# A change to a kernel

A Trainium2 kernel in Tile for eight cores. Each change is traced through the code before it is run; then its result is given, and at the end why.

## The inputs

From the reference program:

~~~python
kernel_name = 'mk_sandwich_d1_jaxref_r4_2019e7'
~~~

The reference program's inputs, by name, type and shape, before any split over the cores:

~~~text
L0_attn_x: bfloat16 [4, 1024, 512]
L0_attn_w_qkv: bfloat16 [1536, 512]
L0_attn_b_qkv: bfloat16 [1536]
L0_attn_w_out: bfloat16 [512, 512]
L0_attn_b_out: bfloat16 [512]
L0_ffn_router_weight: bfloat16 [8, 512]
L0_ffn_gate_up_proj: bfloat16 [8, 704, 512]
L0_ffn_down_proj: bfloat16 [8, 512, 352]
L0_ffn_sh_gate_w: bfloat16 [1408, 512]
L0_ffn_sh_up_w: bfloat16 [1408, 512]
L0_ffn_sh_down_w: bfloat16 [512, 1408]
L0_ffn_shared_gate_w: bfloat16 [1, 512]
~~~

## The kernel

This version passes the check below.

~~~python
import math
import ml_dtypes
import numpy as np
from concourse import bass, mybir
from concourse.libnrt import PhysicalAddress, get_dma_mask_from_physical, logical_to_physical_core_id
ALL = ("core_a", "core_b", "hbm")
BF = mybir.dt.bfloat16
HF = mybir.dt.float16
F32 = mybir.dt.float32
U32 = mybir.dt.uint32
I32 = mybir.dt.int32
ACT = mybir.ActivationFunctionType
ALU = mybir.AluOpType
AX = mybir.AxisListType
RG = [list(range(8))]
EPS = 1e-5
NT = 15
ROW = 514
FAR = 1 << 20
def input_shard_spec():
    return {
        "L0_attn_x": (("core_a", "core_b"), "hbm", None),
        "L0_ffn_gate_up_proj": (ALL, None, None),
        "L0_ffn_down_proj": (ALL, None, None),
        "L0_ffn_sh_gate_w": (ALL, None),
        "L0_ffn_sh_up_w": (ALL, None),
        "L0_ffn_sh_down_w": (ALL, None),
    }
def _consts():
    n_h = 16
    start = 2.0 ** (-(2.0 ** (-(math.log2(n_h) - 3))))
    slope = np.array([start ** (i + 1) for i in range(n_h)], dtype=np.float64)
    lam = np.exp(-slope)
    pos = np.arange(128, dtype=np.float64)
    diff = pos[None, :] - pos[:, None]
    mask = np.zeros((128, 4, 4, 128))
    qdec = np.zeros((128, 4, 128))
    lamn = np.zeros((128, 4, 4, 32))
    kdec = np.zeros((128, 16))
    for g in range(4):
        for j in range(4):
            h = 4 * g + j
            mask[:, j, g, :] = np.where(diff >= 0, lam[h] ** np.maximum(diff, 0), 0.0)
            qdec[32 * j : 32 * j + 32, g, :] = lam[h] ** (pos + 1.0)
            kdec[:, h] = lam[h] ** (127.0 - pos)
            for n in range(4):
                lamn[32 * j : 32 * j + 32, n, g, :] = lam[h] ** (128.0 * n)
    hf = np.float16
    ident_h = np.eye(128).astype(hf)
    upper = (pos[:, None] < pos[None, :]).astype(hf)
    ones_h = np.ones((128, 128), hf)
    hfc = np.concatenate(
        [ident_h, qdec.reshape(128, 512).astype(hf), upper, ones_h, mask.reshape(128, 2048).astype(hf)], axis=1
    )
    bfc = np.eye(128).astype(ml_dtypes.bfloat16)
    odd = np.zeros((128, 8))
    odd[:, 1::2] = 1.0
    iota8 = np.tile(np.arange(8.0), (128, 1))
    e = np.arange(8)
    tri = np.tile(((e[None, :] < e[:, None]) * 128.0).reshape(1, 64), (128, 1))
    thr = np.tile(np.arange(4) * 128.0, (128, 1))
    jv = np.tile(np.arange(16.0) * 128.0, (128, 1))
    fc = np.concatenate([lamn.reshape(128, 512), kdec, odd, iota8, tri, thr, jv], axis=1).astype(np.float32)
    pair = (np.arange(2)[None, :, None] * 512 + np.arange(4)[None, None, :] * 128 + np.arange(128)[:, None, None])
    pair = pair.reshape(128, 8).astype(np.uint32)
    init = np.zeros((128, ROW // 2), np.uint32)
    init[:, ROW // 2 - 1] = FAR
    return hfc, bfc, fc, pair, init
def kernel(tc, ins, outs):
    nc = tc.nc
    PE = mybir.EngineType.PE
    out = outs[0]
    x = ins["L0_attn_x"]
    hfc_np, bfc_np, fc_np, pair_np, init_np = _consts()
    hfc_d = nc.inline_tensor(hfc_np, name="hfc")
    bfc_d = nc.inline_tensor(bfc_np, name="bfc")
    fc_d = nc.inline_tensor(fc_np, name="fc")
    pair_d = nc.inline_tensor(pair_np, name="pairc")
    init_d = nc.inline_tensor(init_np, name="initc")
    hS = nc.dram_tensor("hS", [NT * 128, ROW], HF)
    yD = nc.dram_tensor("yD", [1024, 512], BF)
    with (
        tc.sbuf_pool(name="per", bufs=1) as per,
        tc.sbuf_pool(name="wk", bufs=2) as wk,
        tc.psum_pool(name="ps", bufs=4) as ps,
    ):
        att_cm = tc.sbuf_pool(name="att", bufs=1)
        att = att_cm.__enter__()
        pid = nc.vector.partition_id()
        def psum(shape, dt, name):
            return ps.tile(shape, dt, tag="ps", name=name)
        def psum2(shape, dt, name):
            return ps.tile(shape, dt, tag="sc", name=name)
        order = tc.manual_schedule()
        order.__enter__()
        xs = per.tile([128, 4, 512], BF, name="xs")
        xv = x[:, :, :].rearrange("a (t p) h -> p (a t) h", p=128)
        nc.sync.dma_start(out=xs[:, 0:1], in_=xv[:, 0:1])
        nc.scalar.dma_start(out=xs[:, 1:2], in_=xv[:, 1:2])
        nc.sync.dma_start(out=xs[:, 2:4], in_=xv[:, 2:4])
        hfc = per.tile([128, 2944], HF, name="hfc_s")
        nc.sync.dma_start(out=hfc[:, 0:128], in_=hfc_d[:, 0:128])
        b12 = att.tile([12, 128], BF, name="b12")
        nc.scalar.dma_start(out=b12[:], in_=ins["L0_attn_b_qkv"][:].rearrange("(a b) -> a b", a=12))
        bfc = per.tile([128, 128], BF, name="bfc_s")
        nc.scalar.dma_start(out=bfc[:], in_=bfc_d[:, :])
        wqkv = per.tile([128, 4, 1536], BF, tag="wqkv", name="wqkv")
        for part in (1, 2, 0):
            sl = slice(part * 512, part * 512 + 512)
            nc.sync.dma_start_transpose(out=wqkv[:, :, sl], in_=ins["L0_attn_w_qkv"][sl, :])
        vbias = att.tile([128, 512], BF, name="vbias")
        nc.sync.dma_start(out=vbias[:], in_=ins["L0_attn_b_qkv"][1024:1536].unsqueeze(0).broadcast_to([128, 512]))
        fc = per.tile([128, 512 + 16 + 8 + 8 + 64 + 4 + 16], F32, name="fc_s")
        nc.sync.dma_start(out=fc[:], in_=fc_d[:, :])
        m_gu = att.tile([128, 4, 2, 176], BF, name="m_gu")
        nc.sync.dma_start_transpose(out=m_gu[:, :, 0, :], in_=ins["L0_ffn_sh_gate_w"][:, :])
        nc.sync.dma_start_transpose(out=m_gu[:, :, 1, :], in_=ins["L0_ffn_sh_up_w"][:, :])
        m_egu = att.tile([128, 4, 704], BF, name="m_egu")
        nc.sync.dma_start_transpose(out=m_egu[:], in_=ins["L0_ffn_gate_up_proj"][0, :, :])
        nc.sync.dma_start(out=hfc[:, 896:2944], in_=hfc_d[:, 896:2944])
        m_sd = per.tile([128, 11, 64], BF, name="m_sd")
        nc.sync.dma_start_transpose(out=m_sd[:], in_=ins["L0_ffn_sh_down_w"][:, :])
        wout = att.tile([128, 4, 512], BF, name="wout")
        nc.sync.dma_start_transpose(out=wout[:], in_=ins["L0_attn_w_out"][:, :])
        nc.sync.dma_start(out=hfc[:, 128:896], in_=hfc_d[:, 128:896])
        ednat = att.tile([128, 4, 352], BF, name="ednat")
        nc.sync.dma_start(
            out=ednat[:], in_=ins["L0_ffn_down_proj"][0, :, :].rearrange("(a p) i -> p a i", p=128)
        )
        rwn = att.tile([9, 512], BF, name="rwn")
        nc.sync.dma_start(out=rwn[0:8, :], in_=ins["L0_ffn_router_weight"][:, :])
        nc.sync.dma_start(out=rwn[8:9, :], in_=ins["L0_ffn_shared_gate_w"][:, :])
        obias = att.tile([1, 512], BF, name="obias")
        nc.sync.dma_start(out=obias[:], in_=ins["L0_attn_b_out"][:].rearrange("(a b) -> a b", a=1))
        pairt = per.tile([128, 8], U32, name="pairt")
        nc.sync.dma_start(out=pairt[:], in_=pair_d[:, :])
        initt = att.tile([128, ROW // 2], U32, name="initt")
        nc.sync.dma_start(out=initt[:], in_=init_d[:, :])
        nc.sync.dma_start(
            out=hS[:, :].rearrange("(j p) r -> p j r", p=128),
            in_=initt[:].bitcast(HF).unsqueeze(1).broadcast_to([128, NT, ROW]),
        )
        ident = hfc[:, 0:128]
        qdec = hfc[:, 128:640].rearrange("p (g c) -> p g c", g=4)
        upper = hfc[:, 640:768]
        ones_h = hfc[:, 768:896]
        mask = hfc[:, 896:2944].rearrange("p (a b) -> p a b", a=4)
        lamn = fc[:, 0:512]
        kdec = fc[:, 512:528]
        oddt = fc[:, 528:536]
        iota8 = fc[:, 536:544]
        tri = fc[:, 544:608].rearrange("p (a b) -> p a b", a=8)
        thr = fc[:, 608:612]
        jv = fc[:, 612:628]
        neghalf = per.tile([128, 4], F32, name="neghalf")
        nc.gpsimd.memset(neghalf[:], -0.5)
        ones = per.tile([1, 128], BF, name="ones")
        nc.gpsimd.memset(ones[:], 1.0)
        bd = att.tile([128, 4, 4, 128], HF, name="bd")
        nc.gpsimd.memset(bd[:], 0.0)
        sloc = att.tile([128, 5, 128], F32, name="sloc")
        nc.gpsimd.memset(sloc[:, 0, :], 0.0)
        nc.scalar.activation(sloc[:, 4, 0:1], sloc[:, 0, 0:1], ACT.Silu)
        warm = psum([128, 512], F32, "warm")
        for _ in range(10):
            nc.tensor.matmul(warm[:], bd[:, 0, 0, :], bd[:, 0].rearrange("p g f -> p (g f)"), start=True, stop=True)
        a_gu = per.tile([128, 8, 8, 176], BF, name="a_gu")
        a_egu = per.tile([128, 8, 4, 704], BF, name="a_egu")
        a_ed = per.tile([128, 8, 3, 512], BF, name="a_ed")
        a_st = per.tile([128, 8, 128], HF, name="a_st")
        m_ed = att.tile([128, 3, 512], BF, name="m_ed")
        m_st = per.tile([128, 128], HF, name="m_st")
        def rstd_of(var, rstd, k):
            ve = wk.tile([128, k], F32, tag=f"ve{k}", name="ve")
            nc.vector.tensor_scalar_add(ve[:], var, EPS)
            nc.gpsimd.tensor_tensor(out=rstd, in0=ve[:], in1=neghalf[:, 0:k], op=ALU.pow)
        def stats(src, mv):
            st = wk.tile([128, 6], F32, tag="st", name="st", bufs=4)
            nc.vector.bn_stats(out=st[:], in_=src)
            nc.vector.bn_aggr(out=mv, in_=st[:])
        u = per.tile([128, 4, 512], HF, name="u")
        sh2 = per.tile([128, 4], F32, name="sh2")
        hT = per.tile([128, 4, 512], HF, name="hT")
        rw_s = per.tile([128, 4, 16], BF, name="rw_s")
        sig = per.tile([128, 4], F32, name="sig")
        w12 = per.tile([128, 2, 4], F32, name="w12")
        posu = per.tile([128, 2, 4], U32, name="posu")
        ej = per.tile([1, 16], I32, name="ej")
        if True:
            zk = att.tile([128, 2 * 4 * ROW], HF, tag="zk", name="zk")
            zT = zk[:, 0:2048].rearrange("p (a b) -> p a b", a=4)
            kd = zk[:, 2048:4096].rearrange("p (a b) -> p a b", a=4)
            mv1 = att.tile([128, 4, 2], F32, name="mv1")
            rs1 = att.tile([128, 4], F32, name="rs1")
            zs = []
            def znorm(t):
                z = wk.tile([128, 512], HF, tag="z", name="z", bufs=4)
                nc.vector.tensor_scalar(
                    out=z[:], in0=xs[:, t, :], scalar1=mv1[:, t, 0:1], scalar2=rs1[:, t : t + 1],
                    op0=ALU.subtract, op1=ALU.mult,
                )
                zs.append(z)
            stats(xs[:, 0, :], mv1[:, 0, :])
            stats(xs[:, 1, :], mv1[:, 1, :])
            rstd_of(mv1[:, 0:2, 1], rs1[:, 0:2], 2)
            stats(xs[:, 2, :], mv1[:, 2, :])
            stats(xs[:, 3, :], mv1[:, 3, :])
            rstd_of(mv1[:, 2:4, 1], rs1[:, 2:4], 2)
            for t in range(4):
                znorm(t)
            cc_cm = tc.collective(
                replica_groups=RG,
                shared_outs=[a_gu[:], a_egu[:], a_ed[:], a_st[:], m_gu[:], m_egu[:], m_sd[:]],
                sems=4,
            )
            cc = cc_cm.__enter__()
            sems = cc.sems
            def bcast(k, dst, src, pattern, cc=cc, sems=sems):
                inc = cc.remote_dma_broadcast_einops(dst, src, remote_sem=sems[k], repeat=pattern)
                cc.wait_inc(sems[k], inc, acquire=[dst])
            bt = psum2([128, 12], BF, "bt")
            nc.tensor.transpose(bt[:], b12[:], bfc[0:12, 0:12])
            bcol = att.tile([128, 12], F32, name="bcol")
            nc.scalar.copy(bcol[:], bt[:])
            for t in range(4):
                tp = psum([128, 4, 128], HF, "tp")
                for hc in range(4):
                    nc.tensor.transpose(tp[:, hc, :], zs[t][:, hc * 128 : hc * 128 + 128], ident)
                if t < 3:
                    nc.scalar.copy(zT[:, :, t * 128 : t * 128 + 128], tp[:])
                else:
                    nc.vector.tensor_copy(zT[:, :, t * 128 : t * 128 + 128], tp[:])
            qT = att.tile([128, 4, 512], HF, name="qT")
            qdT = att.tile([128, 4, 512], HF, name="qdT")
            kT = att.tile([128, 4, 512], HF, name="kT")
            vv = att.tile([128, 4, 512], HF, name="vv")
            for g in range(4):
                pk = psum2([128, 512], F32, "pk")
                for hc in range(4):
                    nc.tensor.matmul(
                        pk[:], wqkv[:, hc, 512 + g * 128 : 640 + g * 128], zT[:, hc, :], start=hc == 0, stop=hc == 3
                    )
                nc.scalar.activation(kT[:, g, :], pk[:], ACT.Identity, bias=bcol[:, 4 + g : 5 + g])
            def vproj(t):
                pv = psum([128, 512], F32, "pv")
                for hc in range(4):
                    nc.tensor.matmul(
                        pv[:], zT[:, hc, t * 128 : t * 128 + 128], wqkv[:, hc, 1024:1536], start=hc == 0, stop=hc == 3
                    )
                nc.vector.tensor_tensor(out=vv[:, t, :], in0=pv[:], in1=vbias[:], op=ALU.add)
            def kdecay(n):
                tk = psum2([128, 16, 32], HF, "tk")
                for g in range(4):
                    nc.tensor.transpose(
                        tk[:, 4 * g : 4 * g + 4, :].rearrange("p a b -> p (a b)"), kT[:, g, n * 128 : n * 128 + 128], ident
                    )
                nc.vector.tensor_tensor(
                    out=kd[:, n, :].rearrange("p (h d) -> p h d", h=16),
                    in0=tk[:],
                    in1=kdec.unsqueeze(2).broadcast_to([128, 16, 32]),
                    op=ALU.mult,
                )
            def qproj(g, half):
                ts = slice(half * 256, half * 256 + 256)
                pq = psum([128, 256], F32, "pq")
                for hc in range(4):
                    nc.tensor.matmul(
                        pq[:], wqkv[:, hc, g * 128 : g * 128 + 128], zT[:, hc, ts], start=hc == 0, stop=hc == 3
                    )
                nc.scalar.activation(qT[:, g, ts], pq[:], ACT.Identity, bias=bcol[:, g : g + 1])
            def qdecay(half):
                ts = slice(half * 256, half * 256 + 256)
                for g in range(4):
                    nc.vector.tensor_tensor(
                        out=qdT[:, g, ts].rearrange("p (n c) -> p n c", n=2),
                        in0=qT[:, g, ts].rearrange("p (n c) -> p n c", n=2),
                        in1=qdec[:, g : g + 1, :].broadcast_to([128, 2, 128]),
                        op=ALU.mult,
                    )
            vproj(0)
            for t in range(1, 4):
                kdecay(t - 1)
                vproj(t)
            kdecay(3)
            qproj(0, 0)
            qproj(1, 0)
            up = psum2([128, 4, 4, 32], F32, "up")
            for n in range(4):
                for h in range(16):
                    hs = slice(h * 32, h * 32 + 32)
                    j = h % 4
                    nc.tensor.matmul(
                        up[32 * j : 32 * j + 32, n, h // 4, :], kd[:, n, hs], vv[:, n, hs], start=True, stop=True
                    )
            qproj(2, 0)
            qproj(3, 0)
            nc.vector.tensor_copy(sloc[:, 1, :], up[:, 0].rearrange("p g d -> p (g d)"))
            for n in range(1, 4):
                tmp = wk.tile([128, 128], F32, tag="stmp", name="stmp")
                nc.vector.tensor_mul(tmp[:], sloc[:, n, :], lamn[:, 128:256])
                nc.vector.tensor_add(sloc[:, n + 1, :], tmp[:], up[:, n].rearrange("p g d -> p (g d)"))
            nc.vector.tensor_copy(m_st[:], sloc[:, 4, :])
            bcast(1, a_st[:], m_st[:], "R p f -> S p R f")
            bcast(0, a_gu[:], m_gu[:].rearrange("p a b k -> p (a b) k"), "R p a k -> S p a R k")
            bcast(2, a_egu[:], m_egu[:], "R p a k -> S p R a k")
            par = att.tile([128, 1], F32, name="par")
            nc.vector.tensor_copy(par[:], oddt[:, bass.ds(pid, 1)])
            lamp = att.tile([128, 512], HF, name="lamp")
            nc.scalar.activation(lamp[:], lamn, ACT.Copy, scale=par[:])
            mvo = att.tile([128, 4, 2], F32, name="mvo")
            r2 = att.tile([128, 4], F32, name="r2")
            mvu = att.tile([128, 4, 2], F32, name="mvu")
            r3 = att.tile([128, 4], F32, name="r3")
            sTms, oaccs, aTs, pos_ = {}, {}, {}, {}
            def scores(n):
                cs = slice(n * 128, n * 128 + 128)
                if n < 2:
                    sTm = sTms[n] = att.tile([128, 4, 512], HF, name=f"sTm{n}")
                else:
                    if n == 2:
                        sTms["late"] = per.tile([128, 2, 4, 512], HF, tag="wqkv", name="sTm_late")
                    sTm = sTms[n] = sTms["late"][:, n - 2]
                sc = [psum2([128, 4, 128], F32, f"sc{j}") for j in range(4)]
                for j in range(4):
                    rw = slice(32 * j, 32 * j + 32)
                    for g in range(4):
                        nc.tensor.matmul(sc[j][:, g, :], kT[rw, g, cs], qT[rw, g, cs], start=True, stop=True)
                for j in range(4):
                    src = sc[j][:].rearrange("p g c -> p (g c)")
                    if True:
                        raw = att.tile([128, 512], HF, tag="raw", name="raw", bufs=2)
                        nc.scalar.copy(raw[:], src)
                        nc.vector.tensor_tensor(out=sTm[:, j, :], in0=raw[:], in1=mask[:, j, :], op=ALU.mult)
            def intra(n):
                oacc = oaccs[n] = psum([128, 4, 128], F32, "oacc")
                for j in (0, 1, 2, 3):
                    for g in range(4):
                        h = 4 * g + j
                        nc.tensor.matmul(
                            oacc[32 * j : 32 * j + 32, g, :],
                            vv[:, n, h * 32 : h * 32 + 32],
                            sTms[n][:, j, g * 128 : g * 128 + 128],
                            start=g == 0, stop=False, skip_group_check=True,
                        )
            def states():
                carry = att.tile([128, 4, 128], HF, name="carry")
                nc.vector.tensor_tensor(
                    out=carry[:], in0=a_st[:, bass.ds(pid & 6, 1), :].broadcast_to([128, 4, 128]),
                    in1=lamp[:].rearrange("p (n f) -> p n f", n=4), op=ALU.mult,
                )
                for j in range(4):
                    rw = slice(32 * j, 32 * j + 32)
                    nc.vector.tensor_tensor(
                        out=bd[rw].rearrange("p n g f -> p (n g) f")[:, :, 32 * j : 32 * j + 32],
                        in0=carry[rw].rearrange("p n (g d) -> p (n g) d", g=4),
                        in1=sloc[rw, 0:4].rearrange("p n (g d) -> p (n g) d", g=4),
                        op=ALU.add,
                    )
            def inter(n):
                cs = slice(n * 128, n * 128 + 128)
                for g in range(4):
                    nc.tensor.matmul(
                        oaccs[n][:, g, :], bd[:, n, g, :], qdT[:, g, cs], start=False, stop=g == 3, skip_group_check=True
                    )
                aT = aTs[n] = att.tile([128, 4, 128], HF, tag="aT", name="aT", bufs=2)
                nc.scalar.copy(aT[:], oaccs[n][:])
            def proj(t):
                po = pos_[t] = psum([128, 512], F32, "po")
                nc.tensor.matmul(po[:], ones[:], obias[:], start=True, stop=False)
                for g in range(4):
                    nc.tensor.matmul(po[:], aTs[t][:, g, :], wout[:, g, :], start=False, stop=g == 3)
                stats(po[:], mvo[:, t, :])
                rstd_of(mvo[:, t, 1:2], r2[:, t : t + 1], 1)
            def resid(t):
                nc.vector.scalar_tensor_tensor(
                    out=u[:, t, :], in0=pos_[t][:], scalar=r2[:, t : t + 1], in1=xs[:, t, :], op0=ALU.mult, op1=ALU.add
                )
                stats(u[:, t, :], mvu[:, t, :])
                rstd_of(mvu[:, t, 1:2], r3[:, t : t + 1], 1)
            nms = {}
            def norm(t):
                nm = wk.tile([128, 1], F32, tag="nm", name="nm")
                nc.vector.scalar_tensor_tensor(
                    out=nm[:], in0=mvu[:, t, 0:1], scalar=-1.0, in1=r3[:, t : t + 1], op0=ALU.mult, op1=ALU.mult
                )
                nc.scalar.activation(
                    hrow[:, 0, t, 0:512], u[:, t, :], ACT.Identity, bias=nm[:], scale=r3[:, t : t + 1]
                )
                nc.vector.scalar_tensor_tensor(
                    out=sh2[:, t : t + 1], in0=mvo[:, t, 0:1], scalar=-1.0, in1=r2[:, t : t + 1],
                    op0=ALU.mult, op1=ALU.mult,
                )
                nc.gpsimd.tensor_copy(hrow[:, 1, t, 0:512], hrow[:, 0, t, 0:512])
            def htrans(t):
                tp2 = psum([128, 4, 128], HF, "tp2")
                for hc in range(4):
                    nc.tensor.transpose(tp2[:, hc, :], hrow[:, 0, t, hc * 128 : hc * 128 + 128], ident)
                nc.scalar.copy(hT[:, :, t * 128 : t * 128 + 128], tp2[:])
            gv = a_gu[:].rearrange("p a r k -> p a (r k)")
            acts = []
            def shared_gu(half, lo, hi):
                if not acts:
                    acts.append(per.tile([128, 11, 512], BF, tag="wqkv", name="act"))
                act = acts[0]
                ts = slice(half * 256, half * 256 + 256)
                for b in range(lo, hi):
                    bs = slice(b * 128, b * 128 + 128)
                    pg = psum2([128, 256], F32, "pg")
                    pu = psum2([128, 256], F32, "pu")
                    for hc in range(4):
                        nc.tensor.matmul(pg[:], gv[:, 2 * hc, bs], hT[:, hc, ts], start=hc == 0, stop=hc == 3)
                    for hc in range(4):
                        nc.tensor.matmul(pu[:], gv[:, 2 * hc + 1, bs], hT[:, hc, ts], start=hc == 0, stop=hc == 3)
                    sg = wk.tile([128, 256], BF, tag="sg", name="sg", bufs=2)
                    nc.scalar.activation(sg[:], pg[:], ACT.Silu)
                    nc.vector.tensor_mul(act[:, b, ts], pu[:], sg[:])
            def own_down():
                for b, lo in enumerate((0, 128, 224)):
                    td = psum([128, 4, 128], BF, "td")
                    for a in range(4):
                        nc.tensor.transpose(td[:, a, :], ednat[:, a, lo : lo + 128], bfc[:])
                    nc.scalar.copy(m_ed[:, b, :], td[:].rearrange("p a b -> p (a b)"))
                nc.gpsimd.memset(m_ed[0:32, 2, :], 0.0)
                rT = psum([128, 4, 16], BF, "rT")
                for hc in range(4):
                    nc.tensor.transpose(rT[:, hc, 0:9], rwn[:, hc * 128 : hc * 128 + 128], bfc[0:9, 0:9])
                nc.scalar.copy(rw_s[:, :, 0:9], rT[:, :, 0:9])
            hrow_t = att.tile([128, 2 * 4 * ROW], HF, tag="zk", name="hrow")
            hrow = hrow_t[:].rearrange("p (k t r) -> p k t r", k=2, t=4)
            nc.gpsimd.tensor_copy(
                hrow.rearrange("p k t r -> p (k t) r")[:, :, 512:514].bitcast(U32), pairt[:].unsqueeze(2)
            )
            scores(0)
            for g in range(4):
                qproj(g, 1)
            qdecay(0)
            scores(1)
            own_down()
            bcast(3, a_ed[:], m_ed[:], "R p a k -> S p R a k")
            intra(0)
            qdecay(1)
            states()
            scores(2)
            inter(0)
            intra(1)
            inter(1)
            proj(0)
            scores(3)
            proj(1)
            resid(0)
            intra(2)
            inter(2)
            proj(2)
            norm(0)
            resid(1)
            intra(3)
            inter(3)
            proj(3)
            htrans(0)
            norm(1)
            resid(2)
            htrans(1)
            norm(2)
            resid(3)
            shared_gu(0, 0, 2)
            htrans(2)
            norm(3)
            shared_gu(0, 2, 4)
            htrans(3)
            lg = psum([128, 4, 16], F32, "lg")
            for t in range(4):
                for hc in range(4):
                    nc.tensor.matmul(
                        lg[:, t, 0:9], hT[:, hc, t * 128 : t * 128 + 128], rw_s[:, hc, 0:9], start=hc == 0, stop=hc == 3
                    )
            ls = att.tile([128, 4, 16], F32, name="ls")
            nc.vector.tensor_copy(ls[:, :, 0:9], lg[:, :, 0:9])
            mx = att.tile([128, 4, 8], F32, name="mx")
            mi = att.tile([128, 4, 8], U32, name="mi")
            for t in range(4):
                nc.vector.max(out=mx[:, t, :], in_=ls[:, t, 0:8])
                nc.vector.max_index(out=mi[:, t, :], in_max=mx[:, t, :], in_values=ls[:, t, 0:8])
            mif = att.tile([128, 2, 4], F32, name="mif")
            nc.vector.tensor_copy(mif[:], mi[:, :, 0:2].rearrange("p t k -> p k t"))
            oh = att.tile([128, 2, 4, 8], F32, name="oh")
            nc.vector.tensor_tensor(
                out=oh[:].rearrange("p k t e -> p (k t) e"),
                in0=iota8.unsqueeze(1).broadcast_to([128, 8, 8]),
                in1=mif[:].rearrange("p k t -> p (k t)").unsqueeze(2).broadcast_to([128, 8, 8]),
                op=ALU.is_equal,
            )
            ms = att.tile([128, 4, 8], HF, name="ms")
            nc.vector.tensor_add(ms[:], oh[:, 0], oh[:, 1])
            shared_gu(0, 4, 6)
            rk = psum([128, 8, 8], F32, "rk")
            rkv = rk[:].rearrange("p a b -> p (a b)")
            msv = ms[:].rearrange("p a b -> p (a b)")
            tt = psum([128, 8], F32, "tt")
            for t in range(4):
                nc.tensor.matmul(tt[:], ones_h, ms[:, t, :], start=t == 0, stop=t == 3)
            nc.tensor.matmul(rkv[:, 0:32], upper, msv, start=True, stop=False, skip_group_check=True)
            for s in range(1, 4):
                nc.tensor.matmul(
                    rkv[:, 8 * s : 32], ones_h, msv[:, 0 : 32 - 8 * s], start=False, stop=s == 3, skip_group_check=True
                )
            cmp_ = att.tile([128, 8, 4], F32, name="cmp_")
            nc.vector.tensor_tensor(
                out=cmp_[:], in0=tt[:].unsqueeze(2).broadcast_to([128, 8, 4]),
                in1=thr.unsqueeze(1).broadcast_to([128, 8, 4]), op=ALU.is_gt,
            )
            ntl = att.tile([128, 8], F32, name="ntl")
            nc.vector.tensor_reduce(out=ntl[:], in_=cmp_[:], axis=AX.X, op=ALU.add)
            cs_ = att.tile([128, 8, 8], F32, name="cs_")
            nc.vector.tensor_tensor(out=cs_[:], in0=tri, in1=ntl[:].unsqueeze(1).broadcast_to([128, 8, 8]), op=ALU.mult)
            base = att.tile([128, 8], F32, name="base")
            nc.vector.tensor_reduce(out=base[:], in_=cs_[:], axis=AX.X, op=ALU.add)
            slot = att.tile([128, 4, 8], F32, name="slot")
            nc.vector.tensor_tensor(
                out=slot[:], in0=rk[:, 0:4, :], in1=base[:].unsqueeze(1).broadcast_to([128, 4, 8]), op=ALU.add
            )
            prod = att.tile([128, 2, 4, 8], F32, name="prod")
            nc.vector.tensor_tensor(
                out=prod[:].rearrange("p k t e -> p k (t e)"),
                in0=oh[:].rearrange("p k t e -> p k (t e)"),
                in1=slot[:].rearrange("p t e -> p (t e)").unsqueeze(1).broadcast_to([128, 2, 32]),
                op=ALU.mult,
            )
            posf = att.tile([128, 8], F32, name="posf")
            nc.vector.tensor_reduce(
                out=posf[:], in_=prod[:].rearrange("p k t e -> p (k t) e"), axis=AX.X, op=ALU.add
            )
            nc.vector.tensor_copy(posu[:].rearrange("p k t -> p (k t)"), posf[:])
            order.__exit__(None, None, None)
            scat = []
            for t in range(4):
                for k in range(2):
                    i = nc.gpsimd.indirect_dma_start(
                        out=hS[:, :],
                        out_offset=bass.IndirectOffsetOnAxis(ap=posu[:, k, t : t + 1], axis=0),
                        in_=hrow[:, k, t, :],
                        in_offset=None,
                    )
                    for p in scat:
                        tc.declare_no_dep(i.ins, p.ins, reason="slots are unique")
                    scat.append(i)
            shared_gu(0, 6, 11)
            ende = att.tile([1, 8], F32, name="ende")
            nc.vector.scalar_tensor_tensor(
                out=ende[:], in0=ntl[0:1], scalar=128.0, in1=base[0:1], op0=ALU.mult, op1=ALU.add
            )
            ecmp = att.tile([1, 16, 8], F32, name="ecmp")
            nc.vector.tensor_tensor(
                out=ecmp[:], in0=ende[:].unsqueeze(1).broadcast_to([1, 16, 8]),
                in1=jv[0:1].unsqueeze(2).broadcast_to([1, 16, 8]), op=ALU.is_le,
            )
            ejf = att.tile([1, 16], F32, name="ejf")
            nc.vector.tensor_reduce(out=ejf[:], in_=ecmp[:], axis=AX.X, op=ALU.add)
            nc.vector.tensor_scalar_min(ej[:], ejf[:], 7.0)
            dm = att.tile([128, 4], F32, name="dm")
            nc.vector.tensor_sub(dm[:], mx[:, :, 0], mx[:, :, 1])
            th = att.tile([128, 8], F32, name="th")
            nc.scalar.activation(th[:, 0:4], dm[:], ACT.Tanh, scale=0.5)
            nc.scalar.activation(th[:, 4:8], ls[:, :, 8], ACT.Tanh, scale=0.5)
            nc.vector.tensor_scalar(out=w12[:, 0], in0=th[:, 0:4], scalar1=0.5, scalar2=0.5, op0=ALU.mult, op1=ALU.add)
            nc.vector.tensor_scalar(out=w12[:, 1], in0=th[:, 0:4], scalar1=-0.5, scalar2=0.5, op0=ALU.mult, op1=ALU.add)
            nc.vector.tensor_scalar(out=sig[:], in0=th[:, 4:8], scalar1=0.5, scalar2=0.5, op0=ALU.mult, op1=ALU.add)
            shared_gu(1, 0, 11)
        cc_cm.__exit__(None, None, None)
        att_cm.__exit__(None, None, None)
        ffn_cm = tc.sbuf_pool(name="ffn", bufs=1, reuse_waits="tile")
        ffn = ffn_cm.__enter__()
        a_sd = ffn.tile([128, 11, 8, 64], BF, name="a_sd")
        if True:
            act = acts[0]
            dg = ffn.tile([128, 2, 4, 128], HF, name="dg")
            for k in range(2):
                for t in range(4):
                    nc.vector.tensor_scalar_mul(dg[:, k, t, :], ident, w12[:, k, t : t + 1])
            XT = ffn.tile([128, 4, NT * 128], HF, name="XT")
            ids = ffn.tile([128, NT, 2], HF, name="ids")
            tick = ffn.tile([1, 4], HF, name="tick")
            for q, (lo, hi) in enumerate(((0, 256), (256, 640), (640, 1280), (1280, 1920))):
                nc.sync.dma_start_transpose(out=XT[:, :, lo:hi], in_=hS[lo:hi, 0:512])
                if q == 1:
                    nc.sync.dma_start(out=ids[:], in_=hS[:, 512:514].rearrange("(j p) r -> p j r", p=128))
            _, evals = nc.values_load_multi_w_load_instructions(
                ej[0:1, 0:NT], engines=[PE], min_val=0, max_val=7,
                skip_runtime_bounds_check_because="ej counts experts and is clamped to 7",
            )
            ats = {}
            def gate_up(j):
                e = evals[j]
                eg = psum2([128, 352], F32, "eg")
                eu = psum2([128, 352], F32, "eu")
                for hc in range(4):
                    nc.tensor.matmul(
                        eg[:], XT[:, hc, j * 128 : j * 128 + 128], a_egu[:, bass.ds(e, 1), hc, 0:352], start=hc == 0, stop=hc == 3
                    )
                for hc in range(4):
                    nc.tensor.matmul(
                        eu[:], XT[:, hc, j * 128 : j * 128 + 128], a_egu[:, bass.ds(e, 1), hc, 352:704], start=hc == 0, stop=hc == 3
                    )
                es = ffn.tile([128, 352], BF, tag="es", name="es", bufs=3)
                nc.scalar.activation(es[:], eg[:], ACT.Silu)
                at = ats[j] = ffn.tile([128, 352], BF, tag="at", name="at", bufs=3)
                nc.vector.tensor_mul(at[:], eu[:], es[:])
            yscat, aT2s = [], {}
            def atrans(j):
                ap_ = psum([128, 3, 128], BF, "ap_")
                for b, lo in enumerate((0, 128, 224)):
                    nc.tensor.transpose(ap_[:, b, :], ats[j][:, lo : lo + 128], bfc[:])
                aT2 = aT2s[j] = ffn.tile([128, 3, 128], BF, tag="aT2", name="aT2", bufs=3)
                nc.vector.tensor_copy(aT2[:], ap_[:])
            def down(j):
                e = evals[j]
                py = psum([128, 512], F32, "py")
                for b in range(3):
                    nc.tensor.matmul(py[:], aT2s[j][:, b, :], a_ed[:, bass.ds(e, 1), b, :], start=b == 0, stop=b == 2)
                ys = ffn.tile([128, 512], BF, tag="ys", name="ys", bufs=4)
                nc.scalar.copy(ys[:], py[:])
                i = nc.gpsimd.indirect_dma_start(
                    out=yD[:, :],
                    out_offset=bass.IndirectOffsetOnAxis(ap=ids[:, j, :].bitcast(U32), axis=0),
                    in_=ys[:],
                    in_offset=None,
                    bounds_check=1023,
                    oob_is_err=False,
                )
                for p in yscat:
                    tc.declare_no_dep(i.ins, p.ins, reason="pair rows are unique")
                yscat.append(i)
            for j in range(NT):
                gate_up(j)
                if j == 0:
                    for q, lo in enumerate((0, 256, 640, 1280)):
                        nc.gpsimd.tensor_copy(tick[:, q : q + 1], XT[0:1, 0, lo : lo + 1])
                    cc2 = tc.collective(replica_groups=RG, shared_outs=[a_sd[:], tick[:]], sems=1)
                    cc = cc2.__enter__()
                    bcast(0, a_sd[:], m_sd[:], "R p a k -> S p a R k", cc, cc.sems)
                    cc2.__exit__(None, None, None)
                if j >= 1:
                    atrans(j - 1)
                if j >= 2:
                    down(j - 2)
            atrans(NT - 1)
            down(NT - 2)
        a_out = a_egu[:].rearrange("p a b c -> p (a b c)")[:, 0:16384].rearrange("p (t r h) -> p t r h", t=4, r=8)
        with tc.collective(replica_groups=RG, shared_outs=[a_out], sems=4) as cc:
            sems = cc.sems
            Y = ffn.tile([128, 2, 4, 512], BF, name="Y")
            yv = yD[:, :].rearrange("(k t p) h -> p k t h", k=2, p=128)
            shs = {}
            def shared_down(t):
                pd = psum2([128, 512], F32, "pd")
                for b in range(11):
                    nc.tensor.matmul(
                        pd[:], act[:, b, t * 128 : t * 128 + 128], a_sd[:, b].rearrange("p r k -> p (r k)"),
                        start=b == 0, stop=b == 10,
                    )
                s_ = shs[t] = ffn.tile([128, 512], BF, tag="shs", name="s_", bufs=4)
                nc.scalar.activation(s_[:], pd[:], ACT.Identity, scale=sig[:, t : t + 1])
            ov = out[:, :, :].rearrange("b (s t p) h -> t p (b s) h", s=2, p=128)
            pfs, yos = {}, {}
            mv4 = ffn.tile([128, 4, 2], F32, name="mv4")
            r4 = ffn.tile([128, 4], F32, name="r4")
            def combine(t):
                pf = pfs[t] = psum([128, 512], F32, "pf")
                nc.tensor.matmul(pf[:], bfc[:], shs[t][:], start=True, stop=False)
                for k in range(2):
                    nc.tensor.matmul(pf[:], dg[:, k, t, :], Y[:, k, t, :], start=False, stop=k == 1)
                stats(pf[:], mv4[:, t, :])
                rstd_of(mv4[:, t, 1:2], r4[:, t : t + 1], 1)
            def emit(t):
                nb = wk.tile([128, 1], F32, tag="nm", name="nb")
                nc.vector.scalar_tensor_tensor(
                    out=nb[:], in0=mv4[:, t, 0:1], scalar=-1.0, in1=r4[:, t : t + 1], op0=ALU.mult, op1=ALU.mult
                )
                nc.vector.tensor_add(nb[:], nb[:], sh2[:, t : t + 1])
                fn = ffn.tile([128, 512], F32, tag="fn", name="fn", bufs=2)
                nc.scalar.activation(fn[:], pfs[t][:], ACT.Identity, bias=nb[:], scale=r4[:, t : t + 1])
                nc.vector.tensor_add(a_out[:, t, 0], fn[:], u[:, t, :])
                for arm in tc.SwitchCoreId([mybir.EngineType.Pool, mybir.EngineType.SP]):
                    rank = arm.logical % 8
                    chip = [
                        logical_to_physical_core_id(arm.logical - rank + r, arm.node_id_4, trn_type="TRN2")
                        for r in range(8)
                    ]
                    if rank:
                        pa = PhysicalAddress.from_phys(chip[0], node_id=arm.node_id_4)
                        cc.remote_dma(
                            a_out[:, t, rank], a_out[:, t, 0], remote_sem=sems[t], pid=pa.pnc, routing_id=pa.rid,
                            dma_engine_mask=get_dma_mask_from_physical(chip[rank], chip[0]),
                        )
                    else:
                        if t == 0:
                            cc.wait_entry_barrier(synchronizes=[a_out[:, :, 1:8]])
                        inc = sum(get_dma_mask_from_physical(c, chip[0]).bit_count() for c in chip[1:])
                        cc.wait_inc(sems[t], inc, acquire=[a_out[:, t, 1:8]])
                        nc.sync.dma_start(out=ov[t], in_=a_out[:, t])
            down(NT - 1)
            for t in range(4):
                nc.sync.dma_start(out=Y[:, :, t, :], in_=yv[:, :, t, :])
            with tc.manual_schedule(engines={PE, mybir.EngineType.Activation, mybir.EngineType.DVE}):
                shared_down(0)
                shared_down(1)
                combine(0)
                emit(0)
                shared_down(2)
                combine(1)
                emit(1)
                shared_down(3)
                combine(2)
                emit(2)
                combine(3)
                emit(3)
        ffn_cm.__exit__(None, None, None)
~~~

## The check

Each version is built for the chip and then run in the instruction-level simulator with its race detector on. The run must end, and the outputs must be finite and agree with the reference within bounds. A version can fail by a data race, a semaphore race, a deadlock, NaN or inf, wrong values, a read of memory that it has not written, or a refusal by the build. The simulator fills memory that was never written with NaN and refuses most reads of bytes that still belong to an earlier tile. Tile gives a tile its slot at its first write; tiles of one tag take their slots in the order in which the code first writes them, while other ready work may be reordered; a deadlock over slots is found when the kernel is built.

## Change 1, to the kernel above

~~~diff
--- before.py
+++ after.py
@@ -306,13 +306,16 @@
             par = att.tile([128, 1], F32, name="par")
             nc.vector.tensor_copy(par[:], oddt[:, bass.ds(pid, 1)])
             lamp = att.tile([128, 512], HF, name="lamp")
-            nc.scalar.activation(lamp[:], lamn, ACT.Copy, scale=par[:])
+            nc.vector.tensor_scalar_mul(lamp[:], lamn, par[:])
             mvo = att.tile([128, 4, 2], F32, name="mvo")
             r2 = att.tile([128, 4], F32, name="r2")
             mvu = att.tile([128, 4, 2], F32, name="mvu")
             r3 = att.tile([128, 4], F32, name="r3")
             sTms, oaccs, aTs, pos_ = {}, {}, {}, {}
-            def scores(n):
+            def fill(bank, k):
+                for _ in range(k):
+                    nc.tensor.matmul(bank, wout[:, 0, 0:128], wout[:, 0, :], start=True, stop=True, skip_group_check=True)
+            def scores(n, direct=False):
                 cs = slice(n * 128, n * 128 + 128)
                 if n < 2:
                     sTm = sTms[n] = att.tile([128, 4, 512], HF, name=f"sTm{n}")
@@ -327,12 +330,15 @@
                         nc.tensor.matmul(sc[j][:, g, :], kT[rw, g, cs], qT[rw, g, cs], start=True, stop=True)
                 for j in range(4):
                     src = sc[j][:].rearrange("p g c -> p (g c)")
-                    if True:
+                    if direct and j == 0:
+                        nc.vector.tensor_tensor(out=sTm[:, j, :], in0=src, in1=mask[:, j, :], op=ALU.mult)
+                    else:
                         raw = att.tile([128, 512], HF, tag="raw", name="raw", bufs=2)
                         nc.scalar.copy(raw[:], src)
                         nc.vector.tensor_tensor(out=sTm[:, j, :], in0=raw[:], in1=mask[:, j, :], op=ALU.mult)
-            def intra(n):
+            def intra(n, k=0):
                 oacc = oaccs[n] = psum([128, 4, 128], F32, "oacc")
+                fill(oacc[:].rearrange("p g c -> p (g c)"), k)
                 for j in (0, 1, 2, 3):
                     for g in range(4):
                         h = 4 * g + j
@@ -348,14 +354,16 @@
                     out=carry[:], in0=a_st[:, bass.ds(pid & 6, 1), :].broadcast_to([128, 4, 128]),
                     in1=lamp[:].rearrange("p (n f) -> p n f", n=4), op=ALU.mult,
                 )
+                tot = att.tile([128, 4, 128], HF, name="tot")
+                nc.vector.tensor_add(tot[:], carry[:], sloc[:, 0:4])
                 for j in range(4):
                     rw = slice(32 * j, 32 * j + 32)
-                    nc.vector.tensor_tensor(
-                        out=bd[rw].rearrange("p n g f -> p (n g) f")[:, :, 32 * j : 32 * j + 32],
-                        in0=carry[rw].rearrange("p n (g d) -> p (n g) d", g=4),
-                        in1=sloc[rw, 0:4].rearrange("p n (g d) -> p (n g) d", g=4),
-                        op=ALU.add,
-                    )
+                    dst = bd[rw].rearrange("p n g f -> p (n g) f")[:, :, 32 * j : 32 * j + 32]
+                    src = tot[rw].rearrange("p n (g d) -> p (n g) d", g=4)
+                    if j < 3:
+                        nc.vector.tensor_copy(dst, src)
+                    else:
+                        nc.scalar.copy(dst, src)
             def inter(n):
                 cs = slice(n * 128, n * 128 + 128)
                 for g in range(4):
@@ -364,20 +372,31 @@
                     )
                 aT = aTs[n] = att.tile([128, 4, 128], HF, tag="aT", name="aT", bufs=2)
                 nc.scalar.copy(aT[:], oaccs[n][:])
-            def proj(t):
-                po = pos_[t] = psum([128, 512], F32, "po")
+            sto, stu = {}, {}
+            def proj(t, k=0):
+                po = pos_[t] = psum([128, 512], F32, "po") if t < 2 else psum2([128, 512], F32, "po")
+                fill(po[:], k)
                 nc.tensor.matmul(po[:], ones[:], obias[:], start=True, stop=False)
                 for g in range(4):
                     nc.tensor.matmul(po[:], aTs[t][:, g, :], wout[:, g, :], start=False, stop=g == 3)
-                stats(po[:], mvo[:, t, :])
-                rstd_of(mvo[:, t, 1:2], r2[:, t : t + 1], 1)
-            def resid(t):
+            def rsqrt(dst, var):
+                rstd_of(var, dst, 1)
+            def bs_o(t):
+                sto[t] = wk.tile([128, 6], F32, tag="st", name="st", bufs=4)
+                nc.vector.bn_stats(out=sto[t][:], in_=pos_[t][:])
+            def ag_o(t):
+                nc.vector.bn_aggr(out=mvo[:, t, :], in_=sto[t][:])
+                rsqrt(r2[:, t : t + 1], mvo[:, t, 1:2])
+            def mk_u(t):
                 nc.vector.scalar_tensor_tensor(
                     out=u[:, t, :], in0=pos_[t][:], scalar=r2[:, t : t + 1], in1=xs[:, t, :], op0=ALU.mult, op1=ALU.add
                 )
-                stats(u[:, t, :], mvu[:, t, :])
-                rstd_of(mvu[:, t, 1:2], r3[:, t : t + 1], 1)
-            nms = {}
+            def bs_u(t):
+                stu[t] = wk.tile([128, 6], F32, tag="st", name="st", bufs=4)
+                nc.vector.bn_stats(out=stu[t][:], in_=u[:, t, :])
+            def ag_u(t):
+                nc.vector.bn_aggr(out=mvu[:, t, :], in_=stu[t][:])
+                rsqrt(r3[:, t : t + 1], mvu[:, t, 1:2])
             def norm(t):
                 nm = wk.tile([128, 1], F32, tag="nm", name="nm")
                 nc.vector.scalar_tensor_tensor(
@@ -414,13 +433,16 @@
                     sg = wk.tile([128, 256], BF, tag="sg", name="sg", bufs=2)
                     nc.scalar.activation(sg[:], pg[:], ACT.Silu)
                     nc.vector.tensor_mul(act[:, b, ts], pu[:], sg[:])
-            def own_down():
-                for b, lo in enumerate((0, 128, 224)):
-                    td = psum([128, 4, 128], BF, "td")
-                    for a in range(4):
-                        nc.tensor.transpose(td[:, a, :], ednat[:, a, lo : lo + 128], bfc[:])
-                    nc.scalar.copy(m_ed[:, b, :], td[:].rearrange("p a b -> p (a b)"))
-                nc.gpsimd.memset(m_ed[0:32, 2, :], 0.0)
+            def own_down(b):
+                lo = (0, 128, 224)[b]
+                td = psum([128, 4, 128], BF, "td")
+                for a in range(4):
+                    nc.tensor.transpose(td[:, a, :], ednat[:, a, lo : lo + 128], bfc[:])
+                nc.scalar.copy(m_ed[:, b, :], td[:].rearrange("p a b -> p (a b)"))
+                if b == 2:
+                    nc.gpsimd.memset(m_ed[0:32, 2, :], 0.0)
+                    bcast(3, a_ed[:], m_ed[:], "R p a k -> S p R a k")
+            def router_w():
                 rT = psum([128, 4, 16], BF, "rT")
                 for hc in range(4):
                     nc.tensor.transpose(rT[:, hc, 0:9], rwn[:, hc * 128 : hc * 128 + 128], bfc[0:9, 0:9])
@@ -430,42 +452,60 @@
             nc.gpsimd.tensor_copy(
                 hrow.rearrange("p k t r -> p (k t) r")[:, :, 512:514].bitcast(U32), pairt[:].unsqueeze(2)
             )
-            scores(0)
+            scores(0, True)
             for g in range(4):
                 qproj(g, 1)
             qdecay(0)
-            scores(1)
-            own_down()
-            bcast(3, a_ed[:], m_ed[:], "R p a k -> S p R a k")
-            intra(0)
+            scores(1, True)
             qdecay(1)
+            intra(0, 3)
             states()
             scores(2)
+            intra(1, 4)
             inter(0)
-            intra(1)
             inter(1)
+            scores(3)
             proj(0)
-            scores(3)
-            proj(1)
-            resid(0)
-            intra(2)
+            proj(1, 2)
+            bs_o(0)
+            intra(2, 2)
             inter(2)
-            proj(2)
-            norm(0)
-            resid(1)
+            bs_o(1)
+            ag_o(0)
+            proj(2, 2)
+            ag_o(1)
             intra(3)
             inter(3)
-            proj(3)
+            mk_u(0)
+            bs_o(2)
+            bs_u(0)
+            ag_o(2)
+            ag_u(0)
+            proj(3, 2)
+            mk_u(1)
+            bs_o(3)
+            bs_u(1)
+            ag_o(3)
+            norm(0)
+            ag_u(1)
+            mk_u(2)
+            own_down(0)
+            bs_u(2)
+            own_down(1)
             htrans(0)
             norm(1)
-            resid(2)
+            ag_u(2)
+            mk_u(3)
+            own_down(2)
+            bs_u(3)
             htrans(1)
             norm(2)
-            resid(3)
-            shared_gu(0, 0, 2)
+            ag_u(3)
+            router_w()
+            shared_gu(0, 0, 1)
+            norm(3)
             htrans(2)
-            norm(3)
-            shared_gu(0, 2, 4)
+            shared_gu(0, 1, 2)
             htrans(3)
             lg = psum([128, 4, 16], F32, "lg")
             for t in range(4):
@@ -491,7 +531,7 @@
             )
             ms = att.tile([128, 4, 8], HF, name="ms")
             nc.vector.tensor_add(ms[:], oh[:, 0], oh[:, 1])
-            shared_gu(0, 4, 6)
+            shared_gu(0, 2, 5)
             rk = psum([128, 8, 8], F32, "rk")
             rkv = rk[:].rearrange("p a b -> p (a b)")
             msv = ms[:].rearrange("p a b -> p (a b)")
@@ -543,7 +583,7 @@
                     for p in scat:
                         tc.declare_no_dep(i.ins, p.ins, reason="slots are unique")
                     scat.append(i)
-            shared_gu(0, 6, 11)
+            shared_gu(0, 5, 11)
             ende = att.tile([1, 8], F32, name="ende")
             nc.vector.scalar_tensor_tensor(
                 out=ende[:], in0=ntl[0:1], scalar=128.0, in1=base[0:1], op0=ALU.mult, op1=ALU.add
~~~

### Trace

1. Hunks in order.
 - `lamp` moves from ACT to DVE.
 - `fill` is new: k matmuls of `wout` into a bank.
 - `scores` gains `direct`: for j==0 DVE reads PSUM itself, so there is no `raw`.
 - `intra` gains fills into `oacc`.
 - `states` adds `tot` (att, 1024 B per partition), three DVE copies and one ACT copy into `bd`.
 - `proj(t>=2)` takes its bank from tag "sc" and gains fills. Its statistics are split into `bs_o`, `ag_o`, `mk_u`, `bs_u`, `ag_u` (tag "st", 4 slots). `nms` is removed.
 - `own_down(b)` is split, and `bcast(3, ...)` moves into b==2. `router_w` is separated.
 - The call order is rewritten, and `shared_gu` is cut at 1, 2, 5.

2. `lamp`: `tensor_scalar_mul(lamp[:], lamn, par[:])` has fp32 [128,512] in, an fp32 [128,1] scalar and fp16 out, all in SBUF from partition 0. `par` is written by the DVE copy just above. The Trainium skill's vector page warns that a pointer scalar produced by the preceding DVE op is read stale without a semaphore. Tile records this read-after-write and emits the wait, so it closes. The value is the same product.

3. `direct`: in0 is `sc[0]` (PSUM, fp32) and in1 is `mask[:, 0, :]` (SBUF, fp16), with `sTm` in SBUF as output. That is one PSUM input, which is legal for VectorE. The score skips one fp16 rounding, so precision does not drop. Bank `sc[0]` is released by this DVE read.

4. `fill` operands: stationary `wout[:, 0, 0:128]` is [128,128] bf16, moving is [128,512] bf16, and the output is 512 fp32, exactly one bank. `wout` is completely written by its transposing DMA before any use, so no NaN enters.

5. Does filler data leak into `oacc`? `fill` sets the written bits of the whole bank. `intra` then writes quadrant j with `start=g == 0`. The Trainium skill's PSUM page says a first matmul clears the bits of the whole 2 KiB bank over the quadrants it writes. So at j=0, g=0 quadrant 0 is cleared, g=1..3 overwrite clear columns, and j=1..3 do the same in their quadrants. `inter` then adds across all quadrants with bits set everywhere. No filler remains.

6. The same question for `po`: `matmul(po[:], ones[:], obias[:], start=True...)` writes all 128 partitions by 512 columns, so every fill is overwritten and its bits reset. Moving from K=128 to K=1 in one bank is ordered on the PE queue; matmuls start and complete in program order. The fill is a complete start/stop group, so no open group is left for the next start.

7. `states`: `carry` fp16 [128,4,128] plus `sloc[:, 0:4]` fp32 [128,4,128] gives fp16 `tot`. Previously the same fp32 sum was rounded once to fp16 into `bd`; now the rounded value is copied, so bits match. `dst` is [32,16,32] and `src` with g=4, d=32 is [32,16,32]. Partitions 32j start in one quadrant on both sides. j=0..2 on DVE and j=3 on ACT cover all four diagonal blocks; the remainder of `bd` is still the earlier memset zero. ACT waits on `tot`, hence on `a_st`, whose send was issued earlier. No cycle.

8. Tag "ps", four slots: the four `pq` are each read at once. Then come oacc0, oacc1, po0, po1. `inter(0)` and `inter(1)` finish with oacc0 and oacc1 before po0. oacc2 takes a slot freed by `inter(0)`, oacc3 one freed by `inter(1)`. po0 ends at `mk_u(0)` and po1 at `mk_u(1)`, both written before `own_down(0)`. The following td, td, tp2, td, tp2, rT are each read right after writing. No tile waits on a reader later in the code.

9. Tag "sc": after `scores(3)` all four banks are read out by ACT copies. po2 and po3 take two. The next users are pg and pu of `shared_gu(0, 0, 1)`, after `mk_u(2)` and `mk_u(3)`. Even with both held, two other slots exist. Closed.

10. Other tags. "aT" has two slots: aT2 needs `proj(0)`, aT3 needs `proj(1)`; both precede. "st": live pairs are o0/o1, o2/u0, o3/u1, then u2, u3; never above two, and each aggregate precedes the next pair. "wqkv": `sTm_late` is first written in `scores(2)` after `qproj(g,1)`, and `act` is first written after `intra(3)`. "zk": `hrow`'s Pool write waits for the `zT` reads of `qproj(g, 1)`; nothing in `scores(0, True)` or `qproj` needs a Pool result queued behind it.

11. Data order for t=0..3. `ag_o` precedes `mk_u`: (0),(1) early, (2) before `mk_u(2)`, (3) before `mk_u(3)`. `mk_u`, `bs_u`, `ag_u`, `norm`, `htrans` follow for every t; for t=3 `ag_u(3)` comes before `norm(3)`, and `htrans(3)` is later still. `shared_gu` half 0 needs `htrans(0)` and `htrans(1)`, both done. Ranges 0-1, 1-2, 2-5, 5-11 cover 11 blocks once.

12. Could Pool, DVE and ACT close a cycle? Pool runs the pow of `ag_o(3)`, the copy of `norm(0)`, the pow of `ag_u(1)`, the copy of `norm(1)`, the pow of `ag_u(2)`, the `m_ed` memset and the broadcast. The copy of `norm(0)` needs ACT, which needs `nm` from DVE, which needs `r3[0]`, an earlier Pool op. The memset needs ACT's third `td` copy, behind `norm(1)` on ACT; PE reaches that transpose after `htrans(0)`. All dependencies point backwards.

13. `bcast(3)`: all three `m_ed` blocks and the zeroing precede it. Semaphore 3, its pattern and its acquire are unchanged, and it remains before `cc_cm.__exit__`. All ranks send in the same order, so even a blocking wait has its send before it. `rw_s` is written by `router_w()` before `lg`.

14. Space, bytes per partition with 32-byte rounding: per 129760, wk 6464, att 71104 before the change. `tot` adds 1024, giving 208352. 224 KiB less 16 KiB is about 208 KiB, or about 212,800, leaving about 4,400. It fits on the printed allocations. PSUM still has four plus four banks.

15. No fault was found. The riskiest new access is the filler in `oacc`, closed by `start=g == 0` in every quadrant; next is the "sc" slot for po2/po3, closed by `mk_u(2)` and `mk_u(3)` before `shared_gu`. The remaining doubt is the narrow SBUF margin. The forecast is a pass.

Verdict before the run: it passes the check (chance of passing: 88 in 100).

### Result

The version passed the check.

## Why change 1 passed

A near version read memory that it had not written, or went out of bounds:

~~~text
concourse.bass_interp.WorkerFailure: Worker process crashed during simulation: 2 (exit code 1), 6 (exit code 1), 7 (exit code 1)
Worker 2 raised RuntimeError: Attempt to read data for sbuf tensor act_841 (id: 110) accessed memory that's potentially conflicting with
- sTm_late_559 (line 324, id: 78)
(The other workers' errors are in this exception's `raised`, and on stderr.)
~~~

From that version to this one:

~~~diff
--- before.py
+++ after.py
@@ -532,5 +532,5 @@
             ms = att.tile([128, 4, 8], HF, name="ms")
             nc.vector.tensor_add(ms[:], oh[:, 0], oh[:, 1])
-            shared_gu(0, 4, 6)
+            shared_gu(0, 2, 5)
             rk = psum([128, 8, 8], F32, "rk")
             rkv = rk[:].rearrange("p a b -> p (a b)")
@@ -584,5 +584,5 @@
                         tc.declare_no_dep(i.ins, p.ins, reason="slots are unique")
                     scat.append(i)
-            shared_gu(0, 6, 11)
+            shared_gu(0, 5, 11)
             ende = att.tile([1, 8], F32, name="ende")
             nc.vector.scalar_tensor_tensor(
~~~

The place most easily broken is block coverage of `act`. `act` takes tag "wqkv", whose bytes `sTm_late` held before. `shared_down` reads `act[:, b, t * 128 : t * 128 + 128]` for all 11 values of b, and t=0 and t=1 lie in half 0. So the half-0 calls of `shared_gu` must cover blocks 0 to 10.

Here they are (0,1), (1,2), (2,5) and (5,11): each block once. Half 1 is covered by `shared_gu(1, 0, 11)`.

The near version kept `shared_gu(0, 4, 6)` and `shared_gu(0, 6, 11)`, so nothing wrote blocks 2 and 3, columns 0 to 255. At 1024 bytes per block, those two blocks lie in bytes 2048 to 4095 of `act`, inside the 8192 bytes of `sTm_late`.

Worker 2's message names that pair: a read of `act_841` that conflicts with `sTm_late_559`. It does not name the reading instruction; the reader is likely a `shared_down(0)` or `shared_down(1)` matmul. `shared_gu(0, 2, 5)` writes the missing blocks, and `shared_gu(0, 5, 11)` moves the join to match.

The deciding rule, from the message and the stated check, is that the simulator refuses most reads of bytes still belonging to an earlier tile, and it refused this one. The near version on a chip: not run.

The trace in hindsight. The forecast was right. Step 11 decided it: "Ranges 0-1, 1-2, 2-5, 5-11 cover 11 blocks once", the very count the near version fails. Step 10 noted the shared tag "wqkv" but did not link it to that coverage, and step 15 ranked the fillers as riskiest instead.

Recounting step 14 gives 129760 + 6464 + 71104 + 1024 = 208352 bytes, about 4,400 below about 212,800.

The pass settles, for the build and the simulator, the doubt over the narrow SBUF margin, the slots of the "ps", "sc" and "st" tags, and the fillers in `oacc` and `po`. Step 13's aside on "a blocking wait" was not needed: `cc.wait_inc` as called here executes nothing and holds no engine.

To carry over. When a change recuts the ranges of a helper that fills one tile piece by piece, list every call's range and check that together they cover each block the later reader takes, above all where the tile reuses an earlier tile's slot.
